# A change to a kernel

A Trainium2 kernel in raw Bass. Each change is traced through the code before it is run; then its result is given, and at the end why.

## The inputs

From the reference program:

~~~python
kernel_name = 'mk_adaln_ffn_d4_seqx_r8_6ba9fa'
~~~

The reference program's inputs, by name, type and shape:

~~~text
x: float32 [64, 32, 128]
cond_8: float32 [64, 8]
L0_cond_weight: float32 [8, 128, 128]
L0_cond_mask: float32 [128, 128]
L0_cond_bias: float32 [128]
L0_ffn_Wg: float32 [8, 128]
L0_ffn_ln_scale: float32 [8, 128]
L0_ffn_ln_bias: float32 [8, 128]
L0_ffn_W1: float32 [8, 128, 32]
L0_ffn_b1: float32 [8, 32]
L0_ffn_W2: float32 [8, 32, 128]
L0_ffn_b2: float32 [8, 128]
L1_cond_skill_gate: float32 [8, 128, 512]
L1_cond_skill_up: float32 [8, 128, 512]
L1_cond_skill_down: float32 [8, 512, 128]
L1_cond_shared_gate: float32 [128, 512]
L1_cond_shared_up: float32 [128, 512]
L1_cond_shared_down: float32 [512, 128]
L1_ffn_gate_w: float32 [128, 32]
L1_ffn_shared_gate_w: float32 [128, 256]
L1_ffn_shared_up_w: float32 [128, 256]
L1_ffn_shared_down_w: float32 [256, 128]
L1_ffn_routed_gate_w: float32 [32, 128, 256]
L1_ffn_routed_up_w: float32 [32, 128, 256]
L1_ffn_routed_down_w: float32 [32, 256, 128]
L2_cond_W_base: float32 [128, 128]
L2_cond_b_base: float32 [128]
L2_cond_As: float32 [8, 16, 128]
L2_cond_Bs: float32 [8, 128, 16]
L2_ffn_weight: float32 [128, 128]
L2_ffn_ln_gamma: float32 [128]
L2_ffn_ln_beta: float32 [128]
L3_cond_W_up: float32 [8, 256, 128]
L3_cond_b_up: float32 [8, 256]
L3_cond_W_gate: float32 [8, 256, 128]
L3_cond_b_gate: float32 [8, 256]
L3_cond_W_down: float32 [8, 128, 256]
L3_cond_b_down: float32 [8, 128]
L3_ffn_k0: bool [256, 512]
L3_ffn_k1: bool [512, 512]
L3_ffn_k2: bool [512, 128]
L3_ffn_s0: float32 []
L3_ffn_s1: float32 []
L3_ffn_s2: float32 []
~~~

## The kernel

This version passes the check below. Parts that the changes do not touch are left out, as marked.

~~~python
from contextlib import ExitStack
import numpy as np
import concourse.bass as bass
from concourse import mybir
F32 = mybir.dt.float32
F32R = mybir.dt.float32r
BF16 = mybir.dt.bfloat16
# ... lines 8 to 13 stand in the diff
NSEQ, SEQ = 64, 32
NTOK = NSEQ * SEQ
NT = NTOK // P
SPT = P // SEQ
CH = 512
NC = NTOK // CH
TPC = CH // P
E = 8
H0 = 32
I1 = 512
EF, IF = 32, 256
I3 = 256
# ... lines 26 to 29 left out
G1 = worst_groups(2 * NSEQ, E, SPT)
G3 = worst_groups(NSEQ, E, SPT)
GF = NT + EF - 1
# ... lines 33 to 35 left out
W3C = 3 * I3 + 5
RING1, RINGF, RING3, RINGX = 6, 12, 8, 4
MAGIC = 1.5 * 2.0 ** 23
B1, BF = I1 // P, IF // P
UNIT_G1 = NC * B1
UNIT_FS = UNIT_G1 + G1
UNIT_FR = UNIT_FS + NC * BF
UNIT_G3 = UNIT_FR + GF
SINK_G1 = NC
SINK_FS = SINK_G1 + G1
SINK_FR = SINK_FS + NC
SINK_G3 = SINK_FR + GF
def f32_constants():
    p = np.arange(P)[:, None]
    q = np.arange(P)[None, :]
    return {
# ... lines 52 to 54 left out
        "place": np.tile(np.arange(SPT * G1)[None, :], (P, 1)),
        "spill": np.tile(NTOK + SEQ * (np.arange(SPT * G1)[None, :] % (2 * SPT)), (P, 1)),
        "group": np.tile(np.arange(max(G1, GF, G3))[None, :], (P, 1)),
        "steps_seq": np.tile(SPT * np.arange(NSEQ // SPT)[None, :], (P, 1)),
        "rev": np.tile(EF - np.arange(EF)[None, :], (P, 1)),
        "before": (p < q)[:, 0:EF],
        "lane": p,
        "first": p < NSEQ,
        "second": p >= NSEQ,
        "absent": -1000.0 * (p >= NSEQ),
        "inner": np.tile((np.arange(EF * NT)[None, :] % NT != 0), (P, 1)),
# ... lines 66 to 78 left out
    at, where = 0, {}
# ... lines 80 to 99 left out
def at_least(e, sem, value):
    if value > 0:
        e.wait_ge(sem, value)
# ... lines 103 to 114 left out
def chunk(c):
    return slice(c * CH, (c + 1) * CH)
# ... lines 117 to 127 left out
    core = Core()
    core.nc, core.ctx, core.A, core.out = nc, ctx, A, out
    core.where32, core.where16 = where32, where16
    core.S = Signals(nc, ctx)
    memory(core)
    return core
def memory(core):
# ... lines 135 to 140 left out
    def put(name, shape, dt=F32, at=top):
        tensor = nc.alloc_sbuf_tensor_at(name, shape, dt, offset=at[0])
        at[0] += -(-int(np.prod(shape[1:])) * size_of[dt] // 32) * 32
        return tensor
    core.cst = put("cst", [P, sum(n for _, n in core.where32.values())])
    core.csb = put("csb", [P, sum(n for _, n in core.where16.values())], BF16)
    core.xT = put("xT", [P, NTOK])
    core.mixT = put("mixT", [P, NTOK + 2 * P])
    core.small = put("small", [P, 2048])
    core.scratch = put("scratch", [P, 1088])
    core.ints = put("ints", [P, 1024], I32)
    core.hotb1 = put("hotb1", [P, E], BF16)
    core.hotb3 = put("hotb3", [P, E], BF16)
    core.at1 = put("at1", [P, SPT * G1], BF16)
    core.at3 = put("at3", [P, SPT * G3], BF16)
    core.xg = put("xg", [P, RINGX, P])
    core.gated = put("gated", [P, 2, I1])
    core.hid = put("hid", [P, 3, I1])
    core.compared = put("compared", [P, NT * EF])
    core.hotF = put("hotF", [P, NT * EF], BF16)
    core.upto = put("upto", [P, NT * EF], BF16)
    core.shared1 = put("shared1", [P, W1C])
    core.sharedF = put("sharedF", [P, W1F])
    core.adaT = put("adaT", [P, P])
    core.wbT = put("wbT", [P, P])
    core.adbT = put("adbT", [P, P])
    core.bb2 = put("bb2", [P, P])
    core.lng2 = put("lng2", [P, 2])
    core.wraw = put("wraw", [P, P])
    core.wq = put("wq", [P, P])
    core.s3 = put("s3", [P, 3])
    core.w3 = put("w3", [P, RING3, W3C])
    ring, feed = top[0], top[0] + RING1 * W1C * 4
    core.w1 = put("w1", [P, RING1, W1C])
    core.wf = put("wf", [P, RINGF, W1F], at=[ring])
    core.bhi = put("bhi", [P, 2, 4 * CH], F32R, at=[ring])
    core.blo = put("blo", [P, 2, 4 * CH], F32R, at=[ring + 8 * CH * 4])
    assert max(16 * CH * 4, RINGF * W1F * 4) <= RING1 * W1C * 4
    at = [feed]
    core.l0w = put("l0w", [P, (E + 1) * P], at=at)
    core.maskT = core.l0w[:, E * P:]
    core.cond_all = put("cond_all", [P, E * NSEQ], at=at)
    core.scaled = put("scaled", [P, 2, E, CH], at=at)
    core.l0p = put("l0p", [P, L0P], at=at)
    core.w10, core.w20 = core.l0p[:, 0:E * H0], split(core.l0p[:, E * H0:E * H0 + 2 * P], 2)
    core.lnsT, core.wg0, core.b10, core.l0b = (core.l0p[:, L0P - b:L0P - a] for a, b in (
        (E + 3, 3 * E + 3), (3, E + 3), (1, 3), (0, 1)))
    core.b10s = put("b10s", [P, 2], at=at)
    core.w10s = put("w10s", [P, E * H0], at=at)
    core.w10b = put("w10b", [P, E * H0], at=at)
    core.b20 = put("b20", [E, 3 * P], at=at)
    core.b20p = put("b20p", [E, 3 * P], BF16, at=at)
    core.oh0 = put("oh0", [P, NT * E], BF16, at=at)
    core.ohT = put("ohT", [E, NTOK], BF16, at=at)
    core.gated0 = put("gated0", [P, 2, CH], at=at)
    core.h0 = put("h0", [P, 2, 2, CH], at=at)
    core.yT = put("yT", [P, NTOK], at=at)
    core.xhat = put("xhat", [P, NT, P], at=at)
    assert at[0] <= end, (at[0], end)
    at = [feed]
    core.mix_rows = put("mix_rows", [P, NT, P], at=at)
    core.sorted_rows = put("sorted_rows", [P, NT, P], at=at)
    core.sortedT = put("sortedT", [P, NTOK], at=at)
    core.routed = put("routed", [P, NTOK], at=at)
    core.rows2 = put("rows2", [P, NT, P], at=at)
    core.xn = put("xn", [P, NTOK], at=at)
    core.hsT = put("hsT", [P, NC, CH], at=at)
    core.kraw = put("kraw", [P, 2 * F3 + 4 * F3 + 4 * P], U8, at=at)
    core.kf = put("kf", [P, 2 * F3], at=at)
    core.w3a = put("w3a", [P, F3], F32R, at=at)
    core.w3b = put("w3b", [P, 4 * F3], F32R, at=at)
    core.w3d = put("w3d", [P, 4 * P], F32R, at=at)
    assert at[0] <= end, (at[0], end)
# ... lines 214 to 221 stand in the diff
    def dram(name, n):
        return nc.dram_tensor(name, [n, P], F32).ap()
    core.sorted_dram = dram("sorted_dram", NTOK)
    core.routed_dram = dram("routed_dram", NTOK)
    small_tiles(core)
def c32(core, name, rows=P):
    at, n = core.where32[name]
    return core.cst[0:rows, at:at + n]
def c16(core, name, rows=P):
    at, n = core.where16[name]
    return core.csb[0:rows, at:at + n]
def some(core, n):
    core.small_at += n
# ... lines 235 to 243 stand in the diff
    core.wpair, core.hpair, core.hfirst = some(core, 1), some(core, E), some(core, E)
    core.wones, core.atf = core.scratch[:, 0:P], core.scratch[:, P:P + SPT * G1]
    core.route1, core.route3 = Core(), Core()
    for r, groups in ((core.route1, G1), (core.route3, G3)):
        r.groups = groups
        r.hot, r.hotb, r.at = ((core.hpair, core.hotb1, core.at1) if r is core.route1 else
                               (core.hfirst, core.hotb3, core.at3))
        r.upto, r.place = some(core, E), some(core, 1)
        r.src, r.dst, r.first = some_ints(core, SPT * groups), some_ints(core, SPT * groups), some_ints(core, groups)
    core.scale1 = some(core, SPT * G1)
    core.var = [some(core, TPC) for _ in range(2 * NC)]
    core.rstd = [some(core, TPC) for _ in range(2 * NC)]
    core.stats0, core.best0, core.stats2 = some(core, 6 * NT), some(core, NT), some(core, 6 * NT)
    core.bestF, core.score = some(core, NT), some(core, NT)
    core.placeF, core.firstF, core.tileF = some_ints(core, NT), some_ints(core, GF), some_ints(core, GF)
    core.countF, core.beginF, core.pairsF, core.earlierF = (some(core, 1)[0:EF, :] for _ in range(4))
    core.ofpair, core.onehotF = some(core, 4 * P)[0:EF, :], some(core, GF)[0:EF, :]
    core.maskF = some(core, GF)
# ... lines 262 to 267 stand in the diff
    return 2 + E // 2 * (c + 1)
LAYER1_ROUND = 2 + E // 2 * NC
def sync_program(core, e):
    A, S = core.A, core.S
    e.dma_start(core.xT[:, chunk(0)], A["xT"][:, chunk(0)]).then_inc(S["got_xT0"], 16)
# ... lines 273 to 275 left out
    e.dma_start(core.xT[:, chunk(2)], A["xT"][:, chunk(2)]).then_inc(S["got_xT2"], 16)
    e.dma_start(core.cst[:, :], A["cst"]).then_inc(S["got_cst"], 16)
    e.dma_start(core.shared1[:, :], A["w1c"][0]).then_inc(S["got_shared1"], 16)
    for to, of in ((core.adaT[:, :], A["adaT"]), (core.wbT[:, :], A["wbT"]), (core.adbT[:, :], A["adbT"]),
                   (core.bb2[:, :], A["bb2"].partition_broadcast(P)), (core.lng2[:, :], A["lng2"]), (core.wraw[:, :], A["wraw"])):
        e.dma_start(to, of).then_inc(S["got_w2"], 16)
    for i in range(3):
        e.dma_start(core.s3[:, i:i + 1], A[f"s{i}"].partition_broadcast(P)).then_inc(S["got_s3"], 16)
    e.dma_start(core.sharedF[:, :], A["w1f"][0]).then_inc(S["got_sharedF"], 16)
    e.wait_ge(S["route_first"], 1)
# ... lines 286 to 292 stand in the diff
            for name, at, n in (("k0", 0, 2 * F3), ("k1", 2 * F3, 4 * F3), ("k2", 6 * F3, 4 * P)):
                e.dma_start(core.kraw[:, at:at + n], A[name]).then_inc(S["got_k"], 16)
    e.wait_ge(S["route_first"], 2)
    for i in range(RING3):
# ... lines 297 to 308 stand in the diff
    for t in range(NT):
# ... lines 310 to 326 stand in the diff
    e.memset(core.halves, -0.5).then_inc(S["halves"], 1)
    e.wait_ge(S["got_l0p"], 16)
    e.tensor_tensor(split(core.w10s[:, :], E), split(core.w10, E), bc(core.lnsT[:, 0:E], H0), ALU.mult).then_inc(S["w10s"], 1)
    e.tensor_tensor(split(core.w10b[:, :], E), split(core.w10, E), bc(core.lnsT[:, E:2 * E], H0), ALU.mult).then_inc(S["w10b"], 1)
# ... lines 331 to 335 left out
    for g in range(G1):
        if g >= RINGX:
            e.wait_ge(S["gu"], UNIT_G1 + g - RINGX + 1)
        gpsimd_columns(core, e, core.route1, g)
    e.memset(core.routed[:, :], 0.0).then_inc(S["routed_zero"], 1)
    for j in range(NT):
# ... lines 342 to 345 left out
        e.indirect_dma_start(core.sorted_dram, bass.IndirectOffsetOnAxis(core.placeF[:, j:j + 1], 0),
                             core.mix_rows[:, j, :], None).then_inc(S[f"sorted_{j % 4}"], 16)
    e.wait_ge(S["kept_routed"], 16 * NT)
    for c in range(NC):
        for t in range(TPC):
            j = c * TPC + t
            e.indirect_dma_start(core.rows2[:, j, :], None, core.routed_dram,
                                 bass.IndirectOffsetOnAxis(core.placeF[:, j:j + 1], 0)).then_inc(S[f"back_{c}"], 16)
# ... lines 354 to 359 left out
    for i in range(G3):
        e.wait_ge(S["gu"], UNIT_G3 + i - RINGX + 1)
        gpsimd_columns(core, e, core.route3, i)
def gpsimd_power(core, e, n):
# ... lines 364 to 371 stand in the diff
    interleave([(2, tensor_maps(core, e)), (1, tensor_routing(core, e)),
                *((rounds_of(c), tensor_layer0(core, e, c)) for c in range(NC)),
                (LAYER1_ROUND, tensor_mixture1(core, e))])
    tensor_ffn1(core, e)
# ... lines 376 to 382 left out
def tensor_maps(core, e):
    S, bank = core.S, core.bank
    for c in range(NC):
        k = 4 * (c % 2)
        for g in range(E):
            if g == 0:
                at_least(e, S["gelu0"], 2 * (c - 2) + 1)
# ... lines 390 to 394 left out
            elif g % 2:
                yield
        yield
def tensor_routing(core, e):
    S, b = core.S, core.bank[7]
    for _ in range(13):
        yield
    for nth, r in ((1, core.route1), (2, core.route3)):
        W = SPT * r.groups
# ... lines 404 to 417 left out
        made = e.matmul(b[0:1, 160:160 + W], c16(core, "ones")[:, 0:1], r.at[:, :], start=True, stop=True)
# ... lines 419 to 430 left out
def tensor_layer0(core, e, c):
    S, bank = core.S, core.bank
# ... lines 433 to 448 left out
        made = e.matmul(bank[b2][:, t * E:(t + 1) * E], core.yT[:, tile[t]], core.wg0, start=True, stop=True)
    made.then_inc(S["logits0"], 1)
    at_least(e, S["x1"], c - 1)
# ... lines 452 to 460 left out
        made = e.transpose(half[:, block(t)], core.oh0[:, j * E:(j + 1) * E], c16(core, "ident"))
# ... lines 462 to 465 left out
    elif c == 2:
# ... lines 467 to 469 left out
    for h, k, k2 in ((0, b0, b2), (1, b3, b1)):
# ... lines 471 to 475 left out
        elif c == 3:
            yield
            e.wait_ge(S["gelu0"], 2 * c + 1)
        e.matmul(bank[k][:, :], core.w10s[:, block(h)], core.yT[:, chunk(c)], start=True, stop=True).then_inc(S["up0"], 1)
        e.wait_ge(S["ohT"], c + 1)
        e.matmul(bank[k2][:, :], core.csb[0:E, spread + h * P:spread + (h + 1) * P], core.ohT[:, chunk(c)],
# ... lines 482 to 485 left out
    to = bank[b1][:, :]
    for h in range(2):
        e.matmul(to, core.w20[:, h, :], core.h0[:, i, h, :], start=h == 0, stop=False)
    for n in range(3):
        made = e.matmul(to, core.b20p[:, block(n)], core.ohT[:, chunk(c)], start=False, stop=n == 2)
    made.then_inc(S["out0"], 1)
def tensor_first(core, e, n, w, width, xT, wide):
    S, bank = core.S, core.bank
    if wide:
        g, u, at = n % 2, 2 + n % 2, 0
    else:
        g = u = n % 4
        at = width
# ... lines 499 to 501 left out
        made = e.matmul(bank[u][:, at + b * P:at + (b + 1) * P], w[:, width + b * P:width + (b + 1) * P], xT, start=True, stop=True)
    made.then_inc(S["gu"], 1)
def tensor_first_shared(core, e, n, w, b, width, xT):
    S, bank = core.S, core.bank
    e.matmul(bank[n % 2][:, :], w[:, block(b)], xT, start=True, stop=True)
    e.matmul(bank[2 + n % 2][:, :], w[:, width + b * P:width + (b + 1) * P], xT, start=True, stop=True).then_inc(S["gu"], 1)
def tensor_mixture1(core, e):
    S, bank = core.S, core.bank
    def first_products(n):
# ... lines 511 to 513 left out
        elif n == 1:
            e.wait_ge(S["x1"], 3)
        at_least(e, S["hid"], n - 1)
        if n < UNIT_G1:
            c, b = divmod(n, B1)
            e.wait_ge(S["x1"], c + 1)
            tensor_first_shared(core, e, n, core.shared1, b, I1, core.xT[:, chunk(c)])
        else:
            g = n - UNIT_G1
# ... lines 523 to 525 left out
    def second_products(n):
        e.wait_ge(S["hid"], n + 1)
        if n < UNIT_G1:
            c, b = divmod(n, B1)
            if b == 0:
                if c == 0:
                    e.wait_ge(S["yT"], 4)
                elif c == 1:
                    e.wait_ge(S["x1"], 4)
                at_least(e, S["sink"], c - 1)
            e.matmul(bank[4 + c % 2][:, :], core.shared1[:, 2 * I1 + b * P:2 * I1 + (b + 1) * P], core.hid[:, n % 3, :],
                     start=b == 0, stop=b == B1 - 1).then_inc(S["down"], 1)
        else:
            g = n - UNIT_G1
            s = SINK_G1 + g
            e.wait_ge(S["sink"], s - 1)
            for b in range(B1):
# ... lines 543 to 553 stand in the diff
    def first_products(n):
        e.wait_ge(S["hid"], n - 1)
        c, b = divmod(n - UNIT_FS, BF)
        if n == UNIT_FS:
            e.wait_ge(S["got_sharedF"], 16)
        tensor_first_shared(core, e, n, core.sharedF, b, IF, core.mixT[:, chunk(c)])
    def second_products(n):
        c, b = divmod(n - UNIT_FS, BF)
        if b == 0:
            e.wait_ge(S["sink"], SINK_FS + c - 1)
            if c == 1:
                e.wait_ge(S["totals_read"], 1)
        e.wait_ge(S["hid"], n + 1)
        e.matmul(bank[4 + c % 2][:, :], core.sharedF[:, 2 * IF + b * P:2 * IF + (b + 1) * P], core.hid[:, n % 3, :],
                 start=b == 0, stop=b == BF - 1).then_inc(S["down"], 1)
    def turn_mixture(c):
        if c == 0:
            e.wait_ge(S["prepared2_read"], 1)
        at_least(e, S["mix_rows"], c)
        transposes(core, e, 7, lambda t: core.mixT[:, block(c * TPC + t)]).then_inc(S["mix_turned"], 1)
    e.wait_ge(S["sink"], SINK_FS)
    for j in range(NT):
        h, at = divmod(j, NT // 2)
        made = e.matmul(bank[6 - h][:, at * EF:(at + 1) * EF], core.mixT[:, block(j)], core.gate_w, start=True, stop=True)
        if at == NT // 2 - 1:
            made.then_inc(S["logitsF"], 1)
    first_products(UNIT_FS)
    turn_mixture(0)
    first_products(UNIT_FS + 1)
    second_products(UNIT_FS)
    e.wait_ge(S["uptoF"], 1)
    last = split(core.upto[:, :], EF)[:, :, NT - 1]
    e.matmul(bank[6][:, :], c16(core, "not_before"), core.hotF[:, :], start=True, stop=False)
    e.matmul(bank[6][:, :], c16(core, "ones"), core.upto[:, :], start=False, stop=True)
    e.matmul(bank[5][:, 0:EF], c16(core, "ones"), last, start=True, stop=True)
    e.matmul(bank[5][0:EF, 64:65], last, c16(core, "ones")[:, 0:1], start=True, stop=True).then_inc(S["countedF"], 1)
    first_products(UNIT_FS + 2)
    e.wait_ge(S["countF"], 1)
    e.matmul(bank[5][0:EF, 65:66], c32(core, "before", EF), core.countF, start=True, stop=True).then_inc(S["begunF"], 1)
    second_products(UNIT_FS + 1)
    turn_mixture(1)
    first_products(UNIT_FS + 3)
    e.wait_ge(S["pairsF"], 1)
    e.matmul(bank[5][0:EF, 66:67], c32(core, "before", EF), core.pairsF, start=True, stop=True).then_inc(S["earlierF"], 1)
    second_products(UNIT_FS + 2)
    turn_mixture(2)
    first_products(UNIT_FS + 4)
    second_products(UNIT_FS + 3)
# ... lines 602 to 605 left out
        made = e.matmul(bank[6][:, 64 * k:64 * k + GF], core.ofpair[:, block(k)], core.onehotF, start=True, stop=True)
    made.then_inc(S["pairs"], 1)
    for n in range(UNIT_FS + 5, UNIT_FR):
        first_products(n)
        second_products(n - 1)
    second_products(UNIT_FR - 1)
    def turn(t):
        if t == 0:
            e.wait_ge(S["pairs_read"], 1)
        elif t == 1:
            e.wait_ge(S["mix_rows"], NC)
        e.wait_ge(S[f"got_sorted_{t // TPC}"], 16)
        at_least(e, S["sortedT"], t - 1)
        e.transpose(bank[6 + t % 2][:, 0:P], core.sorted_rows[:, t, :], c32(core, "ident")).then_inc(S["sorted_turned"], 1)
    def first_pair(p):
        n = UNIT_FR + p
# ... lines 622 to 628 stand in the diff
        e.wait_ge(S["sink"], s - 1)
        e.wait_ge(S["hid"], n + 1)
        for b in range(BF):
            made = e.matmul(bank[4 + s % 2][:, 0:P], core.hid[:, n % 3, block(b)], core.wf[:, p % RINGF, 2 * IF + b * P:2 * IF + (b + 1) * P],
                            start=b == 0, stop=b == BF - 1)
        made.then_inc(S["down"], 1)
# ... lines 635 to 643 left out
def tensor_layer2(core, e):
    S, bank = core.S, core.bank
# ... lines 646 to 650 left out
    for c in range(NC):
# ... lines 652 to 654 left out
        e.matmul(bank[c][:, :], core.wq[:, :], core.xn[:, chunk(c)], start=True, stop=True).then_inc(S["quantised"], 1)
def tensor_chunk2(core, e, c):
    S, bank = core.S, core.bank
# ... lines 658 to 666 left out
    e.matmul(bank[b1][:, :], core.adaT[:, :], core.xT[:, chunk(c)], start=True, stop=True).then_inc(S["lowered"], 1)
# ... lines 668 to 670 left out
    for t in range(TPC):
        to = bank[b0][:, block(t)]
        e.matmul(to, core.xT[:, tile[t]], core.wbT[:, :], start=True, stop=False)
        made = e.matmul(to, core.hsT[:, c, block(t)], core.adbT[:, :], start=False, stop=True)
# ... lines 675 to 680 left out
def tensor_mixture3(core, e):
    S, bank = core.S, core.bank
    def first_products(i):
        n = UNIT_G3 + i
        if i == 0:
            e.wait_ge(S["x3"], NC)
        e.wait_ge(S["hid"], n - 3)
        e.wait_ge(S[f"got_w3_{i % RING3}"], 16 * (i // RING3 + 1))
# ... lines 689 to 699 stand in the diff
        if i < G3:
            first_products(i)
        if 0 <= i - 2 < G3:
            second_products(i - 2)
def ffn3_order():
    for f in range(4):
        yield "first", 0, f
    for c in range(NC):
        for f in range(4):
            yield "second", c, f
            for g in ((0, 1), (2,), (3,), ())[f]:
                if c + 1 < NC:
                    yield "first", c + 1, g
# ... lines 713 to 718 left out
PLACE3 = {step: n + 1 for n, step in enumerate(s for s in ffn3_order() if s[0] in ("first", "second"))}
def tensor_ffn3(core, e):
    S, bank = core.S, core.bank
    for what, c, f in ffn3_order():
        if what == "third":
            at_least(e, S["turned4"], c - 1)
            e.wait_ge(S["evicted3"], PLACE3["second", c, 3])
            for x in range(8):
                f, half = divmod(x, 2)
                made = e.matmul(bank[6 + c % 2][:, :], core.w3d[:, block(f)], (core.bhi, core.blo)[half][:, c % 2, chunk(f)],
# ... lines 729 to 731 left out
        if what == "turn":
            e.wait_ge(S["x4"], c + 1)
            transposes(core, e, 6 + c % 2, lambda t: core.xT[:, block(c * TPC + t)]).then_inc(S["x4_turned"], 1)
            continue
        n = PLACE3[what, c, f]
        k = n % 6
        at_least(e, S["evicted3"], n - 6)
# ... lines 739 to 745 stand in the diff
            e.wait_ge(S["evicted3"], PLACE3["first", c, 3])
            for x in range(8):
                b, half = divmod(x, 2)
                made = e.matmul(bank[k][:, :], core.w3b[:, b * F3 + f * P:b * F3 + (f + 1) * P],
                                (core.ahi, core.alo)[half][:, c % 2, chunk(b)], start=x == 0, stop=x == 7)
        made.then_inc(S["made3"], 1)
def scalar_program(core, e):
    A, S = core.A, core.S
    e.dma_start(core.l0w[:, :], A["l0w"]).then_inc(S["got_l0w"], 16)
    e.dma_start(core.l0p[:, :], A["l0p"]).then_inc(S["got_l0p"], 16)
    e.dma_start(core.xT[:, chunk(1)], A["xT"][:, chunk(1)]).then_inc(S["got_xT1"], 16)
    e.dma_start(core.xT[:, chunk(3)], A["xT"][:, chunk(3)]).then_inc(S["got_xT3"], 16)
# ... lines 758 to 768 left out
def scalar_maps(core, e):
    S = core.S
    for c in range(NC):
# ... lines 772 to 776 left out
        e.activation(core.yT[:, chunk(c)], core.bank[4 * (c % 2)][:, :], ACT.Identity, bias=core.l0b[:, 0:1],
# ... lines 778 to 780 left out
    S = core.S
# ... lines 782 to 785 left out
    e.activation(core.ex, core.cond2, ACT.Exp, bias=core.minus1, scale=1.0).then_inc(S["ex"], 1)
def scalar_layer0(core, e, c):
    S, bank = core.S, core.bank
# ... lines 789 to 793 left out
    e.activation(core.ohT[:, chunk(c)], bank[b2][0:E, 0:CH // 2].bitcast(BF16), ACT.Copy).then_inc(S["ohT"], 1)
    e.wait_ge(S["xhat_turned"], c + 1)
    e.activation(core.yT[:, chunk(c)], bank[b3][:, :], ACT.Copy).then_inc(S["xh_turned"], 1)
    yield
    for h, k in ((0, b0 if c < 3 else b3), (1, b3)):
# ... lines 799 to 802 left out
        at_least(e, S["h0"], 2 * c + h - 1)
# ... lines 804 to 806 left out
def scalar_gate(core, e, n, width, func, k):
    S = core.S
    at_least(e, S["hid"], n - 1)
    e.wait_ge(S["gu"], n + 1)
    e.activation(core.gated[:, n % 2, 0:width], core.bank[k][:, 0:width], func).then_inc(S["gated"], 1)
def scalar_mixture1(core, e):
    for n in range(UNIT_FS):
        scalar_gate(core, e, n, CH, ACT.Gelu_apprx_tanh, n % 2)
        yield
def scalar_ffn1(core, e):
    S, bank = core.S, core.bank
    def rows_of_mixture(c):
# ... lines 819 to 821 left out
        for t in range(TPC):
            j = c * TPC + t
            made = e.activation(core.mix_rows[:, j, :], bank[7][:, block(t)], ACT.Copy, scale=core.score[:, j:j + 1])
        made.then_inc(S["mix_rows"], 1)
    scalar_gate(core, e, UNIT_FS, CH, ACT.Silu, UNIT_FS % 2)
    e.wait_ge(S["hotF"], 2)
    e.activation(core.score, core.bestF, ACT.Sigmoid).then_inc(S["score"], 1)
    for m in range(1, NC * BF):
        if m <= NC:
            rows_of_mixture(m - 1)
        scalar_gate(core, e, UNIT_FS + m, CH, ACT.Silu, (UNIT_FS + m) % 2)
    def tile(t):
        e.wait_ge(S["sorted_turned"], t + 1)
        e.activation(core.sortedT[:, block(t)], bank[6 + t % 2][:, 0:P], ACT.Copy).then_inc(S["sortedT"], 1)
# ... lines 836 to 843 left out
def scalar_chunk2(core, e, c):
    S, bank = core.S, core.bank
# ... lines 846 to 850 left out
    e.activation(core.xn[:, chunk(c)], bank[2 * c + 1][:, :], ACT.Identity, bias=core.lng2[:, 1:2],
                 scale=core.lng2[:, 0:1]).then_inc(S["xnT"], 1)
    yield
def scalar_mixture3(core, e):
    S, bank = core.S, core.bank
    def gate(i):
        n = UNIT_G3 + i
        e.wait_ge(S["hid"], n - 1)
        e.wait_ge(S["gu"], n + 1)
        for b in range(I3 // P):
# ... lines 861 to 885 stand in the diff
            e.wait_ge(S["x4_turned"], c + 1)
            e.activation(core.x_out[:, c * TPC:(c + 1) * TPC, :], split(bank[6 + c % 2][:, :], TPC), ACT.Copy).then_inc(S["turned4"], 1)
            continue
        n = PLACE3[what, c, f]
        e.wait_ge(S["made3"], n)
        if what == "first":
            if c >= 2:
                e.wait_ge(S["made3"], PLACE3["second", c - 2, 3])
            e.activation(core.ahi[:, c % 2, chunk(f)], bank[n % 6][:, :], ACT.Relu).then_inc(S["high3"], 1)
        else:
            if c >= 2:
                e.wait_ge(S["third3"], c - 1)
            e.activation(core.bhi[:, c % 2, chunk(f)], bank[n % 6][:, :], ACT.Relu).then_inc(S["high3"], 1)
# ... lines 899 to 907 left out
def first_max(core, e, step, logits, m, n, best, tmp, hot, done=None):
# ... lines 909 to 921 left out
    made = e.tensor_tensor(hot, tmp, bc(top, n), ALU.is_equal)
# ... lines 923 to 927 left out
def mean_var(core, e, step, stats, n, index, eps):
# ... lines 929 to 932 left out
    b = step(e.tensor_tensor(apart, v[:, 1, :], v[:, 4, :], ALU.subtract))
# ... lines 934 to 943 left out
def bf16_parts(e, step, x, parts, rest, done):
# ... lines 945 to 947 left out
    s = step(e.tensor_tensor(rest[:, 0:n], x, parts[:, 0:n], ALU.subtract))
# ... lines 949 to 951 left out
    s = step(e.tensor_tensor(rest[:, n:2 * n], rest[:, 0:n], parts[:, n:2 * n], ALU.subtract))
    e.wait_ge(step.sem, s)
    e.tensor_copy(parts[:, 2 * n:3 * n], rest[:, n:2 * n]).then_inc(done, 1)
def vector_scalings(core, e):
    S, nseq = core.S, CH // SEQ
    for c in range(NC):
        for g in range(E):
# ... lines 959 to 965 left out
            if g == 0:
                e.wait_ge(S[f"got_xT{c}"], 16)
                at_least(e, S["mapped"], c - 1)
            e.tensor_tensor(split(core.scaled[:, c % 2, g, :], nseq), split(core.xT[:, chunk(c)], nseq),
                            bc(core.cond_all[:, g * NSEQ + c * nseq:g * NSEQ + (c + 1) * nseq], SEQ), ALU.mult).then_inc(S["scaled"], 1)
            if g % 2:
                yield
def vector_choose(core, e, step):
    S, cond = core.S, core.cond2
# ... lines 975 to 1013 left out
    first, second = c32(core, "first"), c32(core, "second")
# ... lines 1015 to 1022 left out
def vector_route(core, e, step, nth, r):
    S, groups, b = core.S, r.groups, core.bank[7]
    W = SPT * groups
# ... lines 1026 to 1030 left out
    pair, high, to = (core.scratch[0:1, 624 + k * SPT * G1:624 + k * SPT * G1 + W] for k in range(3))
# ... lines 1032 to 1041 left out
    s = step(e.tensor_tensor(start, r.upto, ngroups, ALU.subtract))
    e.wait_ge(step.sem, s)
    s = step(e.scalar_tensor_tensor(pos, start, float(SPT), b[:, 0:E], ALU.mult, ALU.add))
# ... lines 1045 to 1065 left out
    e.tensor_scalar(r.first[0:1, :], expert, float(P if nth == 1 else 0), None, ALU.add).then_inc(S["route_first"], 1)
# ... lines 1067 to 1073 left out
    s = step(e.tensor_scalar(high, pair, float(NSEQ), -float(NSEQ), ALU.is_ge, ALU.mult))
    e.wait_ge(step.sem, s)
    s = step(e.tensor_tensor(high, high, pair, ALU.add))
    e.wait_ge(step.sem, s)
    e.tensor_scalar(r.src[0:1, :], high, float(SEQ), None, ALU.mult).then_inc(S["route_src"], 1)
    s = step(e.scalar_tensor_tensor(to, high, float(SEQ), spill, ALU.mult, ALU.subtract))
    yield
    e.wait_ge(step.sem, s)
    e.tensor_tensor(to, to, b[0:1, 160:160 + W], ALU.mult).then_inc(S["route_read"], 1)
    e.wait_ge(S["route_read"], nth)
    e.tensor_tensor(r.dst[0:1, :], to, spill, ALU.add).then_inc(S["route_dst"], 1)
    yield
def vector_routing(core, e, step):
    yield from vector_choose(core, e, step)
    yield from vector_route(core, e, step, 1, core.route1)
    for _ in range(6):
        yield
    yield from vector_route(core, e, step, 2, core.route3)
    yield from vector_prepare2(core, e, step)
def vector_prepare2(core, e, step):
    S, b = core.S, core.bank[7]
# ... lines 1095 to 1110 left out
    s = step(e.tensor_scalar(core.wq[:, :], core.wq[:, :], MAGIC, -1.0, ALU.subtract, ALU.max))
    e.wait_ge(step.sem, s)
    e.tensor_scalar(core.wq[:, :], core.wq[:, :], 1.0, None, ALU.min).then_inc(S["wq"], 1)
def vector_layer0(core, e, step, c):
    S, bank = core.S, core.bank
# ... lines 1116 to 1134 left out
        made = e.tensor_scalar(core.xhat[:, tiles[t], :], bank[b1][:, block(t)], minus[:, t:t + 1], core.rstd[c][:, t:t + 1],
                               ALU.add, ALU.mult)
# ... lines 1137 to 1140 left out
    for h, k2 in ((0, b2), (1, b1)):
        if c == 3 and h == 1:
            yield
        at_least(e, S["out0"], c - 1)
# ... lines 1145 to 1149 left out
    e.tensor_tensor(core.xT[:, chunk(c)], core.xT[:, chunk(c)], bank[b1][:, :], ALU.add).then_inc(S["x1"], 1)
def vector_hidden(core, e, n, width, up):
    S = core.S
    at_least(e, S["down"], n - 2)
    e.wait_ge(S["gated"], n + 1)
    e.tensor_tensor(core.hid[:, n % 3, 0:width], core.gated[:, n % 2, 0:width], up, ALU.mult).then_inc(S["hid"], 1)
def vector_mixture1(core, e, step):
    S, bank, r = core.S, core.bank, core.route1
    def sink_chunk(c):
        e.wait_ge(S["down"], B1 * (c + 1))
        e.tensor_copy(core.mixT[:, chunk(c)], bank[4 + c % 2][:, :]).then_inc(S["sink"], 1)
    def sink_group(g):
# ... lines 1162 to 1182 stand in the diff
    S, bank = core.S, core.bank
    HT, hot = NT // 2, split(core.hotF[:, :], EF)
    def hidden(m):
        n = UNIT_FS + m
        vector_hidden(core, e, n, CH, bank[2 + n % 2][:, :])
    def sink_chunk(c):
        e.wait_ge(S["down"], UNIT_FS + BF * (c + 1))
        e.tensor_tensor(core.xT[:, chunk(c)], core.xT[:, chunk(c)], bank[4 + c % 2][:, :], ALU.add).then_inc(S["sink"], 1)
    for h in range(2):
        tiles, cols = slice(h * HT, (h + 1) * HT), slice(h * HT * EF, (h + 1) * HT * EF)
        e.wait_ge(S["logitsF"], h + 1)
        run(first_max(core, e, step, split(bank[6 - h][:, 0:HT * EF], HT), HT, EF, core.bestF[:, tiles],
# ... lines 1195 to 1199 left out
    total, begin, place = some(core, EF), some(core, EF), some(core, NT)
    s = step(e.tensor_copy(total, bank[5][:, 0:EF]))
    e.tensor_copy(core.countF, bank[5][0:EF, 64:65]).then_inc(S["countF"], 1)
    e.wait_ge(step.sem, s)
    s = step(e.tensor_tensor_scan(begin, c32(core, "ones")[:, 0:EF], total, 0.0, ALU.mult, ALU.add))
    e.wait_ge(step.sem, s)
    s = step(e.tensor_tensor(begin, begin, total, ALU.subtract))
    def places(h):
        tiles = slice(h * HT, (h + 1) * HT)
        tmp = split(core.compared[:, :], EF)[:, :, tiles]
        e.wait_ge(step.sem, step.n)
        s = step(e.tensor_tensor(tmp, split(bank[6][:, :], EF)[:, :, tiles], bc(begin, HT), ALU.add))
# ... lines 1212 to 1220 left out
    first, last, any_ = (some(core, 1)[0:EF, :] for _ in range(3))
    floor = -0.498
    e.wait_ge(S["begunF"], 1)
    s = step(e.tensor_copy(core.beginF, bank[5][0:EF, 65:66]))
    e.wait_ge(step.sem, s)
    a = step(e.tensor_scalar(first, core.beginF, 1.0 / P, floor, ALU.mult, ALU.add))
# ... lines 1227 to 1230 left out
    a = step(e.tensor_scalar(first, first, MAGIC, None, ALU.add))
# ... lines 1232 to 1234 left out
    a = step(e.tensor_scalar(first, first, MAGIC, None, ALU.subtract))
    e.wait_ge(step.sem, b)
    b = step(e.tensor_scalar(last, last, MAGIC, 1.0, ALU.subtract, ALU.add))
    c = step(e.tensor_scalar(any_, core.countF, 0.5, None, ALU.is_ge))
    e.wait_ge(step.sem, b)
    b = step(e.tensor_tensor(last, last, first, ALU.subtract))
# ... lines 1241 to 1244 left out
    s = step(e.tensor_copy(core.earlierF, bank[5][0:EF, 66:67]))
    e.wait_ge(step.sem, s)
    e.wait_ge(S["pairsF"], 1)
    apart, upto, end = (some(core, 1)[0:EF, :] for _ in range(3))
    past, group = some(core, GF)[0:EF, :], c32(core, "group", EF)[:, 0:GF]
    a = step(e.tensor_tensor(upto, core.earlierF, core.pairsF, ALU.add))
    b = step(e.tensor_tensor(apart, first, core.earlierF, ALU.subtract))
# ... lines 1252 to 1255 left out
    for k, v in enumerate((c32(core, "lane", EF), apart, core.beginF, end)):
        step(e.tensor_scalar(core.ofpair[:, block(k)], c32(core, "ones", EF), v, None, ALU.mult))
    e.wait_ge(step.sem, a)
    e.scalar_tensor_tensor(core.onehotF, group, core.earlierF, past, ALU.is_ge, ALU.subtract).then_inc(S["ofpair"], 1)
    e.tensor_copy(some(core, 1)[0:EF, :], core.earlierF).then_inc(S["totals_read"], 1)
# ... lines 1261 to 1266 left out
    tile, tok, low = (some(core, GF) for _ in range(3))
    e.tensor_scalar(core.firstF, of[0], float(P), float(P), ALU.mult, ALU.add).then_inc(S["firstF"], 1)
# ... lines 1269 to 1272 left out
    step(e.tensor_copy(core.tileF, tile))
    s = step(e.tensor_scalar(tok, tile, c32(core, "lane"), None, ALU.add))
    e.wait_ge(step.sem, s)
    s = step(e.tensor_tensor(low, tok, of[2], ALU.is_ge))
# ... lines 1277 to 1279 left out
    e.tensor_tensor(core.maskF, low, tok, ALU.mult).then_inc(S["pairs_read"], 1)
# ... lines 1281 to 1283 left out
    hidden(7)
    sink_chunk(3)
    def sink_pair(p):
        n, s = UNIT_FR + p, SINK_FR + p
# ... lines 1288 to 1294 stand in the diff
        e.scalar_tensor_tensor(to, bank[4 + s % 2][:, 0:P], core.maskF[:, p:p + 1], to, ALU.mult, ALU.add).then_inc(S["sink"], 1)
    for p in range(GF + 2):
        if p < GF:
            n = UNIT_FR + p
# ... lines 1299 to 1301 left out
def vector_layer2(core, e, step):
    S, bank = core.S, core.bank
# ... lines 1304 to 1311 left out
    most = float(np.float32(128.0 - 1e-5)) / 128.0
    step(e.tensor_scalar(core.most, bank[6][:, 0:1], most, None, ALU.mult))
    s = step(e.tensor_scalar(core.least, bank[6][:, 0:1], -most, None, ALU.mult))
    e.wait_ge(step.sem, s)
    def clipped(c):
        part = core.xn[:, chunk(c)]
        e.tensor_scalar(part, part, core.most, core.least, ALU.min, ALU.max).then_inc(S["clipped"], 1)
    def added(c):
        e.wait_ge(S["quantised"], c + 1)
        e.scalar_tensor_tensor(core.xT[:, chunk(c)], bank[c][:, :], core.beta, core.xT[:, chunk(c)], ALU.mult, ALU.add).then_inc(S["x3"], 1)
# ... lines 1322 to 1326 left out
def vector_chunk2(core, e, step, c, peak):
    S, bank = core.S, core.bank
    b0, b1, nseq = 2 * c, 2 * c + 1, CH // SEQ
# ... lines 1330 to 1332 left out
    e.tensor_tensor(core.xT[:, chunk(c)], core.xT[:, chunk(c)], bank[b0][:, :], ALU.add).then_inc(S["x2"], 1)
# ... lines 1334 to 1338 left out
    e.tensor_tensor(split(core.hsT[:, c, :], nseq), split(bank[b1][:, :], nseq), bc(core.wx[:, c * nseq:(c + 1) * nseq], SEQ),
# ... lines 1340 to 1354 left out
        made = e.tensor_scalar(tile, tile, minus[:, t:t + 1], core.rstd[NC + c][:, t:t + 1], ALU.add, ALU.mult)
# ... lines 1356 to 1360 left out
    step(e.tensor_reduce(peak[:, c:c + 1], core.xn[:, chunk(c)], AX_X, ALU.max, apply_absolute_value=True))
def vector_signs(core, e, step):
    S, kf, s3 = core.S, core.kf, core.s3
# ... lines 1364 to 1383 left out
    step(e.tensor_tensor(core.w3a[:, :], kf[:, 0:F3], kf[:, F3:2 * F3], ALU.subtract))
# ... lines 1385 to 1390 left out
def vector_mixture3(core, e, step):
    S, bank = core.S, core.bank
    def hidden(i):
        n = UNIT_G3 + i
        e.wait_ge(S["down"], n - 2)
        e.wait_ge(S["gated"], n + 1)
        for b in range(I3 // P):
            made = e.scalar_tensor_tensor(core.hid[:, n % 3, block(b)], bank[n % 4][:, I3 + b * P:I3 + (b + 1) * P],
# ... lines 1399 to 1421 stand in the diff
            e.wait_ge(S["third3"], c + 1)
            e.scalar_tensor_tensor(core.xT[:, chunk(c)], bank[6 + c % 2][:, :], core.last_scale, core.xT[:, chunk(c)],
                                   ALU.mult, ALU.add).then_inc(S["x4"], 1)
            continue
        n = PLACE3[what, c, f]
        e.wait_ge(S["high3"], n)
        high, low = (core.ahi, core.alo) if what == "first" else (core.bhi, core.blo)
        e.scalar_tensor_tensor(low[:, c % 2, chunk(f)], bank[n % 6][:, :], 0.0, high[:, c % 2, chunk(f)].bitcast(F32),
                               ALU.max, ALU.subtract).then_inc(S["evicted3"], 1)
def build(nc, A, out, where32, where16):
    with ExitStack() as ctx:
        core = start(nc, ctx, A, out, where32, where16)
# ... lines 1434 to 1439 left out
def laid_out(x):
# ... lines 1441 to 1448 left out
    tokens = get("x").reshape(NTOK, P)
    cond = get("cond_8")
    arrays = {
# ... lines 1452 to 1462 left out
        "w1c": np.concatenate([np.concatenate([get("L1_cond_shared_" + n)[None], get("L1_cond_skill_" + n)])
                               if n != "down" else
                               side(np.concatenate([get("L1_cond_shared_down")[None], get("L1_cond_skill_down")]))
                               for n in ("gate", "up", "down")], 2),
        "w1f": np.concatenate([np.concatenate([get(f"L1_ffn_shared_{n}_w")[None], get(f"L1_ffn_routed_{n}_w")])
                               if n != "down" else
                               side(np.concatenate([get("L1_ffn_shared_down_w")[None], get("L1_ffn_routed_down_w")]))
                               for n in ("gate", "up", "down")], 2),
        "w3c": np.concatenate([turned(get("L3_cond_W_up")), turned(get("L3_cond_W_gate")),
                               side(turned(get("L3_cond_W_down"))),
                               *(turned(get("L3_cond_b_" + n).reshape(E, -1, P)) for n in ("up", "gate", "down"))], 2),
# ... lines 1474 to 1478 left out
def kernel(**inputs):
# ... lines 1480 to 1485 left out
    out = nc.dram_tensor("out_x", (NTOK, P), F32, kind="ExternalOutput").ap()
    build(nc, A, out, where32, where16)
    result = run_bass_kernel_spmd(nc, [{f"in_{n}": a for n, a in arrays.items()}], core_ids=[0]).results[0]["out_x"]
    return result.reshape(NSEQ, SEQ, P)
~~~

## The check

Each version is built for the chip and then run in the instruction-level simulator with its race detector on. The run must end, and the outputs must be finite and agree with the reference within bounds. A version can fail by a data race, a semaphore race, a deadlock, NaN or inf, wrong values, a read of memory that it has not written, or a refusal by the build. The simulator fills memory that was never written with NaN and refuses most reads of bytes that still belong to an earlier tile.

## Change 1, to the kernel above

~~~diff
--- before.py
+++ after.py
@@ -8,6 +8,7 @@
 I32 = mybir.dt.int32
 U8 = mybir.dt.uint8
 ALU = mybir.AluOpType
+ENGINE = mybir.EngineType
 ACT = mybir.ActivationFunctionType
 AX_X = mybir.AxisListType.X
 P = 128
@@ -214,8 +215,9 @@
     at = [feed]
     core.ahi = put("ahi", [P, 2, 4 * CH], F32R, at=at)
     core.alo = put("alo", [P, 2, 4 * CH], F32R, at=at)
-    core.uhi = put("uhi", [P, NTOK + 2 * P], F32R, at=at)
-    core.ulo = put("ulo", [P, NTOK + 2 * P], F32R, at=at)
+    core.uhi = put("uhi", [P, NTOK], F32R, at=at)
+    core.ulo = put("ulo", [P, NTOK], F32R, at=at)
+    core.uT = core.mixT
     core.x_out = split(core.mixT[:, 0:NTOK], NT)
     core.bank = [core.ctx.enter_context(nc.psum_tensor(f"bank{i}", [P, CH], F32)) for i in range(8)]
     core.small_at = core.ints_at = 0
@@ -235,9 +237,10 @@
     assert core.small_at <= core.small.shape[1], core.small_at
     return core.small[:, core.small_at - n:core.small_at]
 def some_ints(core, n):
-    core.ints_at += n
+    at = core.ints_at
+    core.ints_at += -(-n // 4) * 4
     assert core.ints_at <= core.ints.shape[1], core.ints_at
-    return core.ints[:, core.ints_at - n:core.ints_at]
+    return core.ints[:, at:at + n]
 def small_tiles(core):
     core.cond2, core.condT, core.gate_w, core.halves = some(core, E), some(core, NSEQ), some(core, EF), some(core, NT)
     core.minus1, core.ex = some(core, 1), some(core, E)
@@ -262,6 +265,10 @@
     core.absw, core.wx, core.top2, core.top_row = some(core, 1), some(core, NSEQ), some(core, 1), some(core, 1)
     core.beta, core.most, core.least = some(core, 1), some(core, 1), some(core, 1)
     core.last_scale = some(core, 1)
+def entries(core, engine, table, first, n, most):
+    return core.nc.values_load_multi_w_load_instructions(
+        table[0:1, first:first + n], engines=(engine,), min_val=0, max_val=most,
+        skip_runtime_bounds_check_because="the routing makes these entries with minima and maxima")[1]
 def uses(slot, n, ring):
     return (n - slot + ring - 1) // ring
 def rounds_of(c):
@@ -286,7 +293,7 @@
     for g in range(G1):
         if g >= RING1:
             e.wait_ge(S["down"], UNIT_G1 + g - RING1 + 1)
-        row = e.value_load(core.route1.first[0:1, g:g + 1], min_val=0, max_val=E * P)
+        row, = entries(core, ENGINE.SP, core.route1.first, g, 1, E * P)
         e.dma_start(core.w1[:, g % RING1, :], rows_of(A["w1c"])[bass.ds(row, P), :]).then_inc(S[f"got_w1_{g % RING1}"], 16)
         if g == RING1:
             e.wait_ge(S["x1"], NC)
@@ -297,12 +304,14 @@
         sync_third(core, e, i)
     e.wait_ge(S["firstF"], 1)
     e.wait_ge(S["down"], UNIT_FS)
-    for p in range(RINGF):
+    for p in range(4):
         sync_pair(core, e, p)
     for j in range(4):
         e.wait_ge(S[f"sorted_{j}"], 16 * NT // 4)
     for c in range(NC):
         e.dma_start(core.sorted_rows[:, c * TPC:(c + 1) * TPC, :], tiles_of(core.sorted_dram[c * CH:(c + 1) * CH])).then_inc(S[f"got_sorted_{c}"], 16)
+    for p in range(4, RINGF):
+        sync_pair(core, e, p)
     for p in range(RINGF, GF):
         e.wait_ge(S["down"], UNIT_FR + p - RINGF + 1)
         sync_pair(core, e, p)
@@ -310,17 +319,17 @@
         e.wait_ge(S["sink"], SINK_FR + t + EF)
         e.dma_start(core.routed_dram[t * P:(t + 1) * P], core.routed[:, block(t)]).then_inc(S["kept_routed"], 16)
     for i in range(RING3, G3):
-        e.wait_ge(S["sink"], SINK_G3 + i - RING3 + 1)
+        e.wait_ge(S[f"sink3_{i % 2}"], (i - RING3) // 2 + 1)
         sync_third(core, e, i)
     for c in range(NC):
         e.wait_ge(S["turned4"], c + 1)
         e.dma_start(tiles_of(core.out)[:, c * TPC:(c + 1) * TPC, :], core.x_out[:, c * TPC:(c + 1) * TPC, :]).then_inc(S["stored"], 16)
     e.wait_ge(S["stored"], 16 * NC)
 def sync_pair(core, e, p):
-    row = e.value_load(core.firstF[0:1, p:p + 1], min_val=P, max_val=EF * P)
+    row, = entries(core, ENGINE.SP, core.firstF, p, 1, EF * P)
     e.dma_start(core.wf[:, p % RINGF, :], rows_of(core.A["w1f"])[bass.ds(row, P), :]).then_inc(core.S[f"got_wf_{p % RINGF}"], 16)
 def sync_third(core, e, i):
-    row = e.value_load(core.route3.first[0:1, i:i + 1], min_val=0, max_val=(E - 1) * P)
+    row, = entries(core, ENGINE.SP, core.route3.first, i, 1, (E - 1) * P)
     e.dma_start(core.w3[:, i % RING3, :], rows_of(core.A["w3c"])[bass.ds(row, P), :]).then_inc(core.S[f"got_w3_{i % RING3}"], 16)
 def gpsimd_program(core, e):
     S = core.S
@@ -364,8 +373,7 @@
     e.wait_ge(core.S["var"], n + 1)
     e.tensor_tensor(core.rstd[n], core.var[n], core.halves[:, 0:TPC], ALU.pow).then_inc(core.S["rstd"], 1)
 def gpsimd_columns(core, e, r, g):
-    for s in range(SPT):
-        at = e.value_load(r.src[0:1, SPT * g + s:SPT * g + s + 1], min_val=0, max_val=NTOK - SEQ)
+    for s, at in enumerate(entries(core, ENGINE.Pool, r.src, SPT * g, SPT, NTOK - SEQ)):
         made = e.tensor_copy(core.xg[:, g % RINGX, s * SEQ:(s + 1) * SEQ], core.xT[:, bass.ds(at, SEQ)])
     made.then_inc(core.S["xg"], 1)
 def tensor_program(core, e):
@@ -543,11 +551,13 @@
                 made = e.matmul(bank[4 + s % 2][:, 0:P], core.w1[:, g % RING1, 2 * I1 + b * P:2 * I1 + (b + 1) * P],
                                 core.hid[:, n % 3, block(b)], start=b == 0, stop=b == B1 - 1)
             made.then_inc(S["down"], 1)
-    for n in range(UNIT_FS + 1):
+    for n in range(UNIT_FS + 2):
         if n < UNIT_FS:
             first_products(n)
-        if n >= 1:
+        if 1 <= n <= UNIT_G1:
             second_products(n - 1)
+        elif n >= UNIT_G1 + 2:
+            second_products(n - 2)
         yield
 def tensor_ffn1(core, e):
     S, bank = core.S, core.bank
@@ -622,7 +632,7 @@
         e.wait_ge(S[f"got_wf_{p % RINGF}"], 16 * (p // RINGF + 1))
         e.wait_ge(S["hid"], n - 1 if p < 2 else n - 3)
         e.wait_ge(S["sortedT"], min(p + 1, NT))
-        at = e.value_load(core.tileF[0:1, p:p + 1], min_val=0, max_val=NTOK - P)
+        at, = entries(core, ENGINE.PE, core.tileF, p, 1, NTOK - P)
         tensor_first(core, e, n, core.wf[:, p % RINGF, :], IF, core.sortedT[:, bass.ds(at, P)], False)
     def second_pair(p):
         n, s = UNIT_FR + p, SINK_FR + p
@@ -689,11 +699,11 @@
         e.wait_ge(S["xg"], G1 + i + 1)
         tensor_first(core, e, n, core.w3[:, i % RING3, :], I3, core.xg[:, i % RINGX, :], False)
     def second_products(i):
-        n, s = UNIT_G3 + i, SINK_G3 + i
-        e.wait_ge(S["sink"], s - 1)
+        n = UNIT_G3 + i
+        at_least(e, S[f"sink3_{i % 2}"], i // 2 - 1)
         e.wait_ge(S["hid"], n + 1)
         for b in range(I3 // P):
-            made = e.matmul(bank[4 + s % 2][:, 0:P], core.w3[:, i % RING3, 2 * I3 + b * P:2 * I3 + (b + 1) * P],
+            made = e.matmul(bank[4 + i % 4][:, 0:P], core.w3[:, i % RING3, 2 * I3 + b * P:2 * I3 + (b + 1) * P],
                             core.hid[:, n % 3, block(b)], start=b == 0, stop=b == I3 // P - 1)
         made.then_inc(S["down"], 1)
     for i in range(G3 + 2):
@@ -739,7 +749,7 @@
         if what == "first":
             if c == 0 and f == 0:
                 e.wait_ge(S["signs"], 1)
-                e.wait_ge(S["sink"], SINK_G3 + G3)
+            e.wait_ge(S["u_low"], c + 1)
             for x in range(2):
                 made = e.matmul(bank[k][:, :], core.w3a[:, block(f)], (core.uhi, core.ulo)[x][:, chunk(c)], start=x == 0, stop=x == 1)
         else:
@@ -861,25 +871,33 @@
             made = e.activation(core.gated[:, n % 2, block(b)], bank[n % 4][:, block(b)], ACT.Silu,
                                 bias=core.w3[:, i % RING3, 3 * I3 + b:3 * I3 + b + 1], scale=1.0)
         made.then_inc(S["gated"], 1)
-    def high(i):
-        n, s = UNIT_G3 + i, SINK_G3 + i
+    def sink(i):
+        n = UNIT_G3 + i
         if i == 0:
             e.wait_ge(S["route_dst"], 2)
+        at = entries(core, ENGINE.Activation, core.route3.dst, SPT * i, SPT, NTOK + 2 * P - SEQ)
         e.wait_ge(S["down"], n + 1)
-        e.wait_ge(S["sink"], s - 1)
+        at_least(e, S["sink3_0"], i // 2)
         for q in range(SPT):
-            at = e.value_load(core.route3.dst[0:1, SPT * i + q:SPT * i + q + 1], min_val=0, max_val=NTOK + 2 * P - SEQ)
-            made = e.activation(core.uhi[:, bass.ds(at, SEQ)], bank[4 + s % 2][:, q * SEQ:(q + 1) * SEQ], ACT.Identity,
+            made = e.activation(core.uT[:, bass.ds(at[q], SEQ)], bank[4 + i % 4][:, q * SEQ:(q + 1) * SEQ], ACT.Identity,
                                 bias=core.w3[:, i % RING3, W3C - 1:W3C], scale=1.0)
-        made.then_inc(S["high"], 1)
+        made.then_inc(S["sink3_0"], 1)
     for i in range(G3 + 2):
         if i < G3:
             gate(i)
-        if 0 <= i - 2 < G3:
-            high(i - 2)
+        if 0 <= i - 2 < G3 and i % 2 == 0:
+            sink(i - 2)
 def scalar_ffn3(core, e):
     S, bank = core.S, core.bank
+    def high_half(c):
+        if c == 0:
+            e.wait_ge(S["sink3_0"], (G3 + 1) // 2)
+            e.wait_ge(S["sink3_1"], G3 // 2)
+        e.activation(core.uhi[:, chunk(c)], core.uT[:, chunk(c)], ACT.Copy).then_inc(S["u_high"], 1)
+    high_half(0)
     for what, c, f in ffn3_order():
+        if (what, f) == ("second", 0) and c + 1 < NC:
+            high_half(c + 1)
         if what == "third":
             continue
         if what == "turn":
@@ -1162,21 +1180,21 @@
         s = SINK_G1 + g
         if g == 0:
             e.wait_ge(S["route_dst"], 1)
+        at = entries(core, ENGINE.DVE, r.dst, SPT * g, SPT, NTOK + 2 * P - SEQ)
         e.wait_ge(S["down"], UNIT_G1 + g + 1)
         e.wait_ge(S["sink"], s)
         for q in range(SPT):
             slot = SPT * g + q
-            at = e.value_load(r.dst[0:1, slot:slot + 1], min_val=0, max_val=NTOK + 2 * P - SEQ)
-            to = core.mixT[:, bass.ds(at, SEQ)]
+            to = core.mixT[:, bass.ds(at[q], SEQ)]
             made = e.scalar_tensor_tensor(to, bank[4 + s % 2][:, q * SEQ:(q + 1) * SEQ], core.scale1[:, slot:slot + 1], to, ALU.mult, ALU.add)
         made.then_inc(S["sink"], 1)
     e.memset(core.mixT[:, NTOK:], 0.0)
-    for n in range(UNIT_FS + 1):
+    for n in range(UNIT_FS + 2):
         if n < UNIT_FS:
             vector_hidden(core, e, n, CH, bank[2 + n % 2][:, :])
-        if n - 1 >= UNIT_G1:
-            sink_group(n - 1 - UNIT_G1)
-        elif n and n % B1 == 0:
+        if n >= UNIT_G1 + 2:
+            sink_group(n - 2 - UNIT_G1)
+        elif n and n <= UNIT_G1 and n % B1 == 0:
             sink_chunk(n // B1 - 1)
         yield
 def vector_ffn1(core, e, step):
@@ -1288,7 +1306,7 @@
         if p == 0:
             e.wait_ge(S["routed_zero"], 1)
             e.wait_ge(S["pairs_read"], 1)
-        at = e.value_load(core.tileF[0:1, p:p + 1], min_val=0, max_val=NTOK - P)
+        at, = entries(core, ENGINE.DVE, core.tileF, p, 1, NTOK - P)
         to = core.routed[:, bass.ds(at, P)]
         e.wait_ge(S["down"], n + 1)
         e.wait_ge(S["sink"], s)
@@ -1399,23 +1417,30 @@
                                           core.w3[:, i % RING3, 3 * I3 + 2 + b:3 * I3 + 3 + b], core.gated[:, n % 2, block(b)],
                                           ALU.add, ALU.mult)
         made.then_inc(S["hid"], 1)
-    def low(i):
-        s = SINK_G3 + i
-        e.wait_ge(S["high"], i + 1)
+    def sink(i):
+        n = UNIT_G3 + i
+        at = entries(core, ENGINE.DVE, core.route3.dst, SPT * i, SPT, NTOK + 2 * P - SEQ)
+        e.wait_ge(S["down"], n + 1)
+        at_least(e, S["sink3_1"], i // 2)
         for q in range(SPT):
-            at = e.value_load(core.route3.dst[0:1, SPT * i + q:SPT * i + q + 1], min_val=0, max_val=NTOK + 2 * P - SEQ)
-            made = e.scalar_tensor_tensor(core.ulo[:, bass.ds(at, SEQ)], bank[4 + s % 2][:, q * SEQ:(q + 1) * SEQ],
-                                          core.w3[:, i % RING3, W3C - 1:W3C], core.uhi[:, bass.ds(at, SEQ)].bitcast(F32),
-                                          ALU.add, ALU.subtract)
-        made.then_inc(S["sink"], 1)
+            made = e.tensor_scalar(core.uT[:, bass.ds(at[q], SEQ)], bank[4 + i % 4][:, q * SEQ:(q + 1) * SEQ],
+                                   core.w3[:, i % RING3, W3C - 1:W3C], None, ALU.add)
+        made.then_inc(S["sink3_1"], 1)
     for i in range(G3 + 2):
         if i < G3:
             hidden(i)
-        if 0 <= i - 2 < G3:
-            low(i - 2)
+        if 0 <= i - 2 < G3 and i % 2:
+            sink(i - 2)
 def vector_ffn3(core, e):
     S, bank = core.S, core.bank
+    def low_half(c):
+        e.wait_ge(S["u_high"], c + 1)
+        e.tensor_tensor(core.ulo[:, chunk(c)], core.uT[:, chunk(c)], core.uhi[:, chunk(c)].bitcast(F32),
+                        ALU.subtract).then_inc(S["u_low"], 1)
+    low_half(0)
     for what, c, f in ffn3_order():
+        if (what, f) == ("second", 0) and c + 1 < NC:
+            low_half(c + 1)
         if what == "turn":
             continue
         if what == "third":
~~~

### Trace

1. Hunks in order.
- `ENGINE` is added. `uhi`/`ulo` shrink to `NTOK` columns, and `core.uT = core.mixT`.
- `some_ints` pads to 4. `entries` is new and replaces each `value_load` (tables `first`, `src`, `dst`, `firstF`, `tileF`).
- Sync: pairs 0..3, then sorted rows, then pairs 4..11. The w3 reload waits on `sink3_{i % 2}`.
- `tensor_mixture1` and `vector_mixture1` run to `UNIT_FS + 2`, and groups lag by two.
- Layer-3 second products go to banks 4..7 and wait on `sink3_*`. ACT sinks even groups and DVE sinks odd ones, both into `uT`.
- `ffn3`: `high_half`/`low_half` per chunk, with new semaphores `u_high` and `u_low`.

2. SBUF layout. `ahi` and `alo` take 16384 bytes each from `feed`. `uhi` is at 32768..40960 and `ulo` at 40960..49152. In the other overlay, `mix_rows`, `sorted_rows`, `sortedT` and `routed` fill 0..32768, `rows2` is 32768..40960, `xn` is 40960..49152, and `hsT` comes next. So `uhi` lies on `rows2` and `ulo` on `xn`. Their last readers precede `x3`: the quantising matmul reads `xn`, and layer-3 `first_products(0)` waits `x3 >= NC`. `high_half` comes after all sinks. The region shrinks, and the asserts, which cover the other two overlays, still hold.

3. `some_ints` and `entries`. Every `dst`/`src` base is now a multiple of 16 bytes from `ints`, and `SPT * g` keeps that. Does 1024 still hold? The groups number roughly 40 and 23, so the four long tables take about 500, and `first`, `firstF`, `tileF` and `placeF` add under 200. Three ints of padding for each of about nine tables fit. Ranges: `E * P` plus 128 rows ends at the table's (E + 1) * P rows; `EF * P` likewise; destination maximum 2048 + 256 - 32 is the last spill slot. The `[1]` result and the builder's register handling are not printed; nothing visible contradicts them.

4. Layer-1 loop on PE. `UNIT_G1 = 4 * 4 = 16`. n = 0: first(0). n = 1: first(1), second(0). n = 16: first(16), second(15). n = 17: first(17) only. n = 18: first(18), second(16). n = `UNIT_FS + 1`: second(`UNIT_FS - 1`). No unit is lost or doubled. DVE: n = 4, 8, 12, 16 sink chunks 0..3; n = 17 sinks nothing; n = 18 sinks group 0; the last trip sinks group G1 - 1.

5. Is the lag too long for the rings? first(n) waits `hid >= n - 1`, so unit n - 2 has left banks n % 2 and 2 + n % 2. hidden(n) waits `down >= n - 2`, unit n - 3. PE issues that at trip n - 1, before first(n): for n = 18 unit 15 was issued at n = 16, and for n = 19 unit 16 at n = 18. `hid` has three slots and units n - 2, n - 1, n are live, which fits exactly. sink_group(n - 18) waits for second(n - 2), issued right after first(n). second for g = 2 (s = 6) waits `sink >= 5`, which group 0 supplies at DVE trip 18, while PE is at trip 20 and hid of unit 18 precedes that sink. There is no cycle. The w1 reload for g waits for second(g - 6), issued at trip g + 12, before first at trip g + 16.

6. Routing interleaved in the same rounds: the extra trip falls at the end on both PE and DVE, and a sink still pairs with its product of the same trip. Routing uses bank 7; groups use 4 and 5.

7. Sync pairs. `wf` overlays the w1 ring, and `e.wait_ge(S["down"], UNIT_FS)` precedes pairs 0..3 and 4..11 alike. Pair 12 waits `down >= UNIT_FR + 1`. The sorted waits depend on GpSimd's scatter, which needs `mix_rows` and `placeF`, not `wf`. The new order is harmless.

8. Layer-3 banks. Product i goes to bank 4 + i % 4. i = 0..3 wait on nothing; i = 4 waits `sink3_0 >= 1` (group 0), i = 5 `sink3_1 >= 1` (group 1), i = 6 `sink3_0 >= 2` (group 2). Who last read banks 6 and 7? Bank 6's `most`/`least` and bank 7's `xn` activation come before the clip and `quantised`, hence before `x3 >= NC`. Even groups are read by ACT on banks 4 and 6, odd ones by DVE on 5 and 7, so no two engines share a bank unordered.

9. Layer-3 w3 reload. i = 8 waits `sink3_0 >= 1`, i = 9 `sink3_1 >= 1`, i = 10 `sink3_0 >= 2`: each is the sink of group i - 8. That sink follows `down` of its group, which follows both products, the gate bias and the hidden bias. `sink3_0` is raised by ACT alone and `sink3_1` by DVE alone, each after waiting on its own previous sink.

10. Do ACT and DVE write the same `uT` bytes? Real sequences have one destination each. Spill slots repeat modulo `2 * SPT` = 8: group 0 uses 0..3, group 1 uses 4..7, group 2 uses 0..3. Even groups are ACT's and odd ones DVE's. The repeated ACT write waits `at_least(e, S["sink3_0"], i // 2)`: for i = 2 that is 1, group 0 complete. DVE's i = 3 waits `sink3_1 >= 1`.

11. Old contents of `mixT`: PE's layer-1 reads precede, in PE program order, the product whose `down` every sink awaits. DVE's layer-1 writes were awaited by PE through `SINK_FS`.

12. DVE's `sink(1)` reads `route3.dst` with no `route_dst` wait of its own. Previously `high` stood in front. In trip 3, `hidden(3)` waits for `gated` of group 3. ACT issues that gate after `sink(0)` of trip 2, which waits `route_dst` 2. The table is ordered.

13. Progress in layer 3: ACT's trip i is gate(i), then on even i sink(i - 2), which waits for second(i - 2). PE issues that after first(i), needing hid of i - 2 and the sink of i - 6. DVE's hidden(i) needs gate(i) and second(i - 3). Every dependency points to an earlier item. On the ends, even groups number `(G3 + 1) // 2` and odd ones `G3 // 2`, the values `high_half(0)` waits for.

14. `ffn3`. ACT copies chunk 0 after both counts. DVE subtracts after `u_high >= 1`; PE first(0, 0) waits `u_low >= 1`, which also implies all sinks, so banks 4 and 5 are free. Chunk 1 is prepared before each engine's second(0, 0) eviction; PE second(0, 0) comes before first(1, 0), which waits `u_low >= 2`. No loop forms. Output in F32R from Copy and subtract matches the existing Relu/subtract forms; `uhi + ulo` still represents `uT`.

15. `x_out` shares bytes with `uT`. ACT writes chunk c after `x4_turned >= c + 1`, behind `x4`, the third products and first(c), which waited `u_low >= c + 1`. Both readers of `uT` chunk c have finished, and other chunks are not touched.

16. Weighing: no fault is found. The riskiest new access is two engines scattering into `mixT` under `uT`. It is closed by the spill parity and by `e.wait_ge(S["sink3_1"], G3 // 2)` beside its partner. Remaining doubt lies in the unprinted multi-load builder. A pass is expected.

Verdict before the run: it passes the check (chance of passing: 86 in 100).

### Result

The version passed the check. It also gave the right result on a Trainium2 chip.

## Why change 1 passed

A near version failed with a data race:

~~~text
RaceCondition: Single-core race (core 0)
WRITE(mixT_52) without proper synchronization with prior op WRITE(mixT_52) which is Activation instruction #254, but this WRITE is only synchronized with Activation instructions through #253.
Prior Instruction I-1945 : ACT Activation out=[dt.float32@mixT_52_set:R[Activation_tmp_1943][[2304, 128], [1, 32]]] in=[dt.float32@bank6_set:[[512, 128], [1, 32]], dt.float32@w3_76_set+2318:[[6184, 128], [1, 1]], 1, 0] func=ActivationFunctionType.Identity 
[cut]
~~~

From that version to this one:

~~~diff
--- before.py
+++ after.py
@@ -878,4 +878,5 @@
         at = entries(core, ENGINE.Activation, core.route3.dst, SPT * i, SPT, NTOK + 2 * P - SEQ)
         e.wait_ge(S["down"], n + 1)
+        at_least(e, S["sink3_0"], i // 2)
         for q in range(SPT):
             made = e.activation(core.uT[:, bass.ds(at[q], SEQ)], bank[4 + i % 4][:, q * SEQ:(q + 1) * SEQ], ACT.Identity,
@@ -1421,4 +1422,5 @@
         at = entries(core, ENGINE.DVE, core.route3.dst, SPT * i, SPT, NTOK + 2 * P - SEQ)
         e.wait_ge(S["down"], n + 1)
+        at_least(e, S["sink3_1"], i // 2)
         for q in range(SPT):
             made = e.tensor_scalar(core.uT[:, bass.ds(at[q], SEQ)], bank[4 + i % 4][:, q * SEQ:(q + 1) * SEQ],
~~~

The weakest place is the spill area of `mixT`, now written as `core.uT`. The `spill` constant gives place k the column `NTOK + SEQ * (k % (2 * SPT))`, so absent entries of groups 0, 2, 4 share columns on ACT, and those of 1, 3, 5 share them on DVE. Parity keeps the two engines apart, but each engine can rewrite its own columns.

The `down` wait does not order the latest of those rewrites. Product i waits only for `sink3_{i % 2}` at `i // 2 - 1`, which covers group i - 4. The added `at_least(e, S["sink3_0"], i // 2)` covers group i - 2, and DVE has the twin on `sink3_1`.

The near version lacked just these two lines. Its message names an ACT write to `mixT` from `bank6`, so a group with `i % 4 == 2`. The later write is synchronised only through #253, not #254. The second writer is cut: likely ACT's sink two groups later, at a shared spill column.

The message and the repair together point to the rule, though the second writer is cut: program order on ACT does not order two writes of the same bytes. In the kernel before, `high` had `e.wait_ge(S["sink"], s - 1)`, which covered group i - 2 through `high` and `low`. Spill columns are not copied by `high_half`, so harm to the output is unlikely. The near version on a chip: not run.

The trace in hindsight. The forecast was right. Step 10 decides it: it finds the modulo 8, the parity and the own-engine wait, with i = 2 needing `sink3_0` at 1 and i = 3 needing `sink3_1` at 1. Step 16 then names the cross-engine scatter as the riskiest access, and cites parity and the final wait on `sink3_1`; the near run points instead to the same-engine rewrite that step 10 had closed. Step 3 rested on `worst_groups`, which is not printed, for its group counts, and on the unprinted builder of the multi-load. The result settles both doubts for this kernel: the build accepted the tables and the loads, and the chip gave right values.

To carry over. When a sink is split over two engines with one semaphore each, check that each engine waits for its own previous write wherever destinations can repeat, spill columns included; a producer's wait that lags by one more group of the same engine (here group i - 4 in place of i - 2) does not cover it.
